# A change to a kernel

A Trainium2 kernel in raw Bass. Each change is traced through the code before it is run; then its result is given, and at the end why.

## The kernel

This version passes the check below. Parts that the changes do not touch are left out, as marked.

~~~python
import math
from contextlib import ExitStack
import concourse.bass as bass
import numpy as np
from concourse import mybir
F32 = mybir.dt.float32
ALU = mybir.AluOpType
ACT = mybir.ActivationFunctionType
AX = mybir.AxisListType
RMAX = bass.bass_isa.ReduceOp.max
P = 128
STOP = 6
class Engines:
# ... lines 14 to 18 left out
    def sem(self, name):
        return self.ctx.enter_context(self.nc.semaphore(name))
    def stage(self, name):
        for e in self.ORDER[1:]:
            self.progress[e] = self.sem(f"{name}_{e}_done")
            self.count[e] = 0
    def do(self, engine, what, *waits, tell=True):
        step = [[w for w in waits if w is not None], what, None, 1]
        self.queue[engine].append(step)
        if not tell:
            return None
        self.count[engine] += 1
        step[2] = self.progress[engine]
        token = (self.progress[engine], self.count[engine])
        self.last[engine] = token
        return token
# ... lines 35 to 63 left out
def build(nc, D, out):
    NB, S, C = D["x_tok"].shape[1], D["x_T"].shape[2], D["x_T"].shape[0]
    SK = D["ctx_T"].shape[2]
    GB = 4
    NG = NB // GB
    GN = GB * S
    EPS = 1e-5
# ... lines 71 to 73 left out
    NEG = 1e9
    with ExitStack() as ctx:
        def sb(name, shape, dt=F32, scope=ctx):
            return scope.enter_context(nc.sbuf_tensor(name, shape, dt))
        E = Engines(nc, ctx)
        do = E.do
        ps = ctx.enter_context(nc.psum_tensor("ps", [P, 8, 512], F32))
        x_tok = sb("x_tok_sb", [P, NB, C])
        x_Tp = sb("x_T_sb", [P, NB * S + 8])
        x_T = x_Tp[:, 8:].rearrange("p (b t) -> p b t", b=NB)
        ctx_T = sb("ctx_T_sb", [P, NB, SK])
# ... lines 85 to 88 left out
        rows = sb("rows_sb", [P, 3, P])
        gates = sb("gates_sb", [P, 2, 8])
        lams = sb("lams_sb", [P, 4, D["lams"].shape[2]])
        n_mats = D["mats"].shape[1]
        mats = sb("mats_sb", [P, n_mats, P])
        picks = sb("picks_sb", [P, D["picks"].shape[1]])
        stats = sb("stats", [P, NB, 6])
        mv = sb("mv", [P, NB, 2])
        veps = sb("veps", [P, NB])
        rstd = sb("rstd", [P, NB])
        minus_half = sb("minus_half", [P, P])
        EW = max(2 * NE0 * I0 + NE0 * I0, 2 * NE1 * I1 + NE1 * I1)
        expert_w = sb("expert_w", [P, EW])
        PJ = {n: i for i, n in enumerate(PROJ)}
# ... lines 103 to 109 stand in the diff
                for h in range(2)]
        l_picks = E.dma("sync", "picks", picks[:, :], D["picks"])
        l_cols = E.dma("sync", "cols", cols[:, :], D["cols"])
        l_mats = E.dma("sync", "mats", mats[:, :, :], D["mats"])
        a_scope = ExitStack()
        decay_T = sb("decay_T", [P, 8, S], scope=a_scope)
        l_decay = E.dma("sync", "decay", decay_T[:, :, :], D["decay"])
        l_xtok = E.dma("sync", "x_tok", x_tok[:, :, :], D["x_tok"])
        l_ctx = E.dma("sync", "ctx_T", ctx_T[:, :, :], D["ctx_T"])
        l_rows = E.dma("sync", "rows", rows[:, :, :], D["rows"])
        l_gates = E.dma("sync", "gates", gates[:, :, :], D["gates"])
        l_lams = E.dma("sync", "lams", lams[:, :, :], D["lams"])
# ... lines 122 to 124 left out
        down_T = expert_w[:, 2 * n0:3 * n0].rearrange("p (e k c) -> p e k c", e=NE0, c=C)
        l_moe0 = [E.dma("sync", "gate_T", gate_T, D["gate_T"]), E.dma("sync", "up_T", up_T, D["up_T"]),
                  E.dma("sync", "down_T", down_T, D["down_T"])]
        t_half = do("gpsimd", lambda e: e.memset(minus_half[:, :], -0.5))
        t_pad = do("gpsimd", lambda e: e.memset(x_Tp[:, 0:8], 0.0))
        def group(G):
            return slice(G * GB, (G + 1) * GB)
        def layer_stats(G, ready):
# ... lines 133 to 135 left out
            for b in range(G * GB, (G + 1) * GB):
                t2 = do("vector", lambda e, b=b: e.bn_aggr(mv[:, b, :], stats[:, b, :]), t)
            g = group(G)
            t3 = do("gpsimd", lambda e: e.tensor_scalar(veps[:, g], mv[:, g, 1], EPS, None, ALU.add), t2)
            return do("gpsimd", lambda e: e.tensor_tensor(rstd[:, g], veps[:, g], minus_half[:, 0:GB], ALU.pow),
                      t3, t_half)
        def residual(G, summand, ready, times=1.0):
# ... lines 143 to 146 left out
        def normalize(G, ready, dst=None, *waits):
            dst = x_tok if dst is None else dst
            for i, b in enumerate(range(G * GB, (G + 1) * GB)):
                o = dst[:, b, :] if dst is x_tok else dst[:, i, :]
                t = do("vector", lambda e, b=b, o=o: e.tensor_scalar(
                    o, x_tok[:, b, :], mv[:, b, 0:1], rstd[:, b:b + 1], ALU.subtract, ALU.mult), ready, *waits)
            return t
        def turn(src, bank, *waits):
            for i in range(GB):
                t = do("tensor", lambda e, i=i: e.transpose(ps[:, bank, i * S:(i + 1) * S], src(i), ident),
                       *waits, l_mats, tell=i == GB - 1)
            return t
        def bank4(bank):
            return ps[:, bank, :].rearrange("p (b c) -> p b c", b=GB)
        def renew_xT(G, ready, bank, bank_free):
            t = turn(lambda i: x_tok[:, G * GB + i, :], bank, ready, bank_free)
            return do("scalar", lambda e: e.copy(x_T[:, group(G), :], bank4(bank)), t)
        def output():
            for G in range(NG):
                stores.append(E.dma("sync", f"out{G}", out[:, group(G), :], x_tok[:, group(G), :], x_done[G]))
        stores = []
        x_done = [l_xtok] * NG
        xT_done = [l_xT[G * GB // 16] for G in range(NG)]
        E.stage("retention")
# ... lines 171 to 179 stand in the diff
        small = sb("ret_small", [P, 8, NB], scope=a_scope)
        free7 = None
        qkv_ready = [[None] * 3 for _ in range(NG)]
        qk_free = [None, None]
# ... lines 184 to 190 stand in the diff
            old = group_used[G - 2] if G >= 2 else None
            rhs = x_T[:, group(G), :]
            if which == 0:
                t = do("tensor", lambda e: e.matmul(ps[:, 7, :], W("ret_q"), rhs, start=True, stop=True),
                       free7, l_proj, xT_done[G])
                for j in range(2):
                    free7 = do("scalar", lambda e, j=j: e.activation(
                        qB[:, s, j, :], ps[:, 7, :], ACT.Copy, scale=picks[:, j:j + 1]), t, old, l_picks)
            elif which == 1:
                t = do("tensor", lambda e: e.matmul(ps[:, 7, :], W("ret_k"), rhs, start=True, stop=True), free7)
                free7 = do("scalar", lambda e: e.copy(kT[:, s, :], ps[:, 7, :]), t, old)
            else:
                for i in range(GB):
# ... lines 204 to 210 stand in the diff
            G, i = divmod(b, GB)
            s = G % 2
            for q in range(2):
                g = 2 * h + q
                t = do("tensor", lambda e, g=g: e.matmul(
                    ps[:, g, 0:2 * S].rearrange("p (j t) -> p j t", j=2),
                    kT[32 * g:32 * g + 32, s, i * S:(i + 1) * S],
                    qB[32 * g:32 * g + 32, s, :, i * S:(i + 1) * S], start=True, stop=True),
                    qk_free[h], *qkv_ready[G], tell=q == 1)
            a = aT[:, u % 3, :, :, :].rearrange("p g j t -> p g (j t)")
            m = decay_T[:, 4 * h:4 * h + 4, :].rearrange("p (g j) t -> p g (j t)", g=2)
            qk_free[h] = masked[u] = do("vector", lambda e: e.tensor_tensor(
                a, ps[:, 2 * h:2 * h + 2, 0:2 * S], m, ALU.mult), t, l_decay, av_done[u - 3] if u >= 3 else None)
        def ret_values(u):
            b, h = divmod(u, 2)
# ... lines 226 to 250 stand in the diff
        n_u = 2 * NB
        for u in range(n_u + 2):
            if u < n_u:
                ret_scores(u)
            if u % 8 in (1, 2, 3) and u // 8 + 1 < NG:
                ret_project(u // 8 + 1, u % 8 - 1)
            if u >= 1 and u - 1 < n_u:
                ret_values(u - 1)
            if u % 8 == 4 and u >= 8:
                ret_turn(u // 8 - 1)
        t = ret_turn(NG - 1)
        for b in range(NB):
            t2 = do("vector", lambda e, b=b: e.bn_aggr(ymv[:, b, :], ystat[:, b, :]), t)
        mean_h, delta, dvar, v_h, y_scale, y_bias, tmp = [small[:, i, :] for i in range(7)]
        t3 = do("tensor", lambda e: e.matmul(ps[:, 6, 0:NB], headavg, ymv[:, :, 0], start=True, stop=True), t2)
        t4 = do("vector", lambda e: e.tensor_copy(mean_h, ps[:, 6, 0:NB]), t3)
        t5 = do("vector", lambda e: e.tensor_tensor(delta, ymv[:, :, 0], mean_h, ALU.subtract), t4)
        t6 = do("vector", lambda e: e.tensor_tensor(dvar, delta, delta, ALU.mult), t5)
        t7 = do("vector", lambda e: e.tensor_tensor(dvar, dvar, ymv[:, :, 1], ALU.add), t6)
        t8 = do("tensor", lambda e: e.matmul(ps[:, 6, 0:NB], headavg, dvar, start=True, stop=True), t7)
        t9 = do("vector", lambda e: e.tensor_scalar(v_h, ps[:, 6, 0:NB], EPS, None, ALU.add), t8)
        t10 = do("gpsimd", lambda e: e.tensor_tensor(tmp, v_h, minus_half[:, 0:NB], ALU.pow), t9, t_half)
        t11 = do("vector", lambda e: e.tensor_scalar(y_scale, tmp, col("gn_w"), None, ALU.mult), t10, l_cols)
        t12 = do("vector", lambda e: e.tensor_tensor(delta, mean_h, y_scale, ALU.mult), t11)
        t13 = do("vector", lambda e: e.tensor_scalar(y_bias, delta, -1.0, col("gn_b"), ALU.mult, ALU.add), t12)
        bank_free = [None] * 8
        pend = [None] * NG
        for G in range(NG + 2):
            if G < NG:
                for b in range(G * GB, (G + 1) * GB):
                    t = do("scalar", lambda e, b=b: e.activation(
                        yT[:, b, :], yT[:, b, :], ACT.Identity, scale=y_scale[:, b:b + 1],
                        bias=y_bias[:, b:b + 1]), t13)
                bank = G % 3
                for i in range(GB):
                    t2 = do("tensor", lambda e, i=i, G=G, bank=bank: e.matmul(
                        ps[:, bank, i * S:(i + 1) * S], yT[:, G * GB + i, :], W("ret_o"), start=True, stop=True),
                        t, bank_free[bank], tell=i == GB - 1)
                bank_free[bank], pend[G] = residual(G, bank4(bank), t2)
            if G >= 1 and G - 1 < NG:
                g = G - 1
                x_done[g] = normalize(g, pend[g])
                xT_done[g] = bank_free[4 + g % 2] = renew_xT(g, x_done[g], 4 + g % 2, bank_free[4 + g % 2])
        E.join()
        a_scope.close()
# ... lines 296 to 347 stand in the diff
                        free7 = do("vector", lambda e: e.tensor_scalar(
                            qT[:, s, :], ps[:, 7, :], col("xq_b"), 1.0 / (NEG * math.sqrt(8.0)),
                            ALU.add, ALU.mult), t, old)
                elif which == 1:
                    kin = ctx_T[:, group(G), :]
# ... lines 353 to 502 stand in the diff
                        x_done[G], l_rows)
                E.wait("vector", t2)
                free7, pend[G] = residual(G, bank4(7), t)
            def finish(G):
                nonlocal free7
                x_done[G] = normalize(G, pend[G])
                free7 = xT_done[G] = renew_xT(G, x_done[G], 7, free7)
            if differential:
                lam_init = 0.8 - 0.6 * math.exp(-0.3 * 4)
                lw = sb(name + "_lw", [P, 12], scope=scope)
                neg_lam = sb(name + "_neg_lam", [P, 1], scope=scope)
                sub_w = sb(name + "_sub_w", [P, 1], scope=scope)
                for a in range(2):
                    ta = do("vector", lambda e, a=a: e.tensor_tensor(
                        lw[:, 4 * a:4 * a + 4], lams[:, 2 * a, :], lams[:, 2 * a + 1, :], ALU.mult), l_lams)
                for a in range(2):
                    tb = do("vector", lambda e, a=a: e.tensor_reduce(
                        lw[:, 8 + a:9 + a], lw[:, 4 * a:4 * a + 4], AX.X, ALU.add), ta)
                tc = do("scalar", lambda e: e.activation(lw[:, 10:12], lw[:, 8:10], ACT.Exp), tb)
                td = do("vector", lambda e: e.tensor_scalar(lw[:, 8:9], lw[:, 10:11], lam_init, -1.0,
                                                            ALU.add, ALU.mult), tc)
# ... lines 524 to 551 stand in the diff
        def experts(name, G, src_T, ready, gate, up, down, NE, NI, weight, hS, sG, acc, acc_ready, w_ready, st):
            NC = NI // P
            for ex in range(NE):
                for c in range(NC):
                    k = st["k"]
                    st["k"] += 1
                    bg, bu = (k % 3) * 2, (k % 3) * 2 + 1
                    tg = do("tensor", lambda e, c=c, ex=ex, bg=bg: e.matmul(
                        ps[:, bg, :], gate[:, ex, c * P:(c + 1) * P], src_T, start=True, stop=True),
                        ready, st["free"][bg])
                    tu = do("tensor", lambda e, c=c, ex=ex, bu=bu: e.matmul(
                        ps[:, bu, :], up[:, ex, c * P:(c + 1) * P], src_T, start=True, stop=True),
                        st["free"][bu])
                    sl = k % 3
                    st["free"][bg] = ts = do("scalar", lambda e, bg=bg, sl=sl: e.activation(
                        sG[:, sl, :], ps[:, bg, :], ACT.Silu), tg, st["sg"][sl])
                    hp = (ex % 2) * NC + c
                    st["free"][bu] = st["sg"][sl] = th = do("vector", lambda e, bu=bu, sl=sl, hp=hp:
                        e.tensor_tensor(hS[:, hp, :], sG[:, sl, :], ps[:, bu, :], ALU.mult),
                        ts, tu, st["h"][ex % 2])
                if st["todo"]:
                    st["todo"].pop()()
                def down_product(ex=ex, th=th):
                    bank = 6 + st["y"] % 2
# ... lines 576 to 583 left out
                    for i in range(GB):
                        t2 = do("vector", lambda e, i=i: e.scalar_tensor_tensor(
# ... lines 586 to 591 left out
        def moe_top2():
# ... lines 593 to 599 left out
            sc = sb("moe_scalars", [P, 6, NB], scope=scope)
# ... lines 601 to 605 left out
            for G in range(NG):
# ... lines 607 to 609 left out
                free[0] = t3 = do("scalar", lambda e: e.activation(nT[:, :, :], bank4(0), ACT.Identity,
                                                                   scale=col("ln1_g"), bias=col("ln1_b")),
                                  t2, used_nT)
                for i in range(GB):
                    t4 = do("tensor", lambda e, i=i: e.matmul(ps[:, 1, i * C:(i + 1) * C], nT[:, i, :],
# ... lines 615 to 658 left out
            for G in range(NG + 1):
                if G < NG:
                    t = None
                    bank = 6 + st["y"] % 2
                    st["y"] += 1
                    for i in range(GB):
                        t = do("tensor", lambda e, i=i, G=G: e.transpose(
                            ps[:, bank, i * C:(i + 1) * C], x_T[:, G * GB + i, :], ident), st["free"][bank],
                            tell=i == GB - 1)
                    st["free"][bank] = t2 = do("vector", lambda e, G=G: e.tensor_tensor(
                        x_tok[:, group(G), :], x_tok[:, group(G), :], bank4(bank), ALU.add), t, x_done[G])
# ... lines 670 to 674 left out
                if G >= 1:
                    g = G - 1
                    x_done[g] = normalize(g, fin[g])
                    bank = 6 + st["y"] % 2
# ... lines 679 to 682 left out
        def memory():
# ... lines 684 to 710 left out
            for G in range(NG + 2):
                if G < NG:
# ... lines 713 to 718 left out
                    for i in range(GB):
                        c0 = 8 + (G * GB + i) * S
# ... lines 721 to 723 left out
                    mb = mT[:, :].unsqueeze(1).broadcast_to([P, GB, S])
# ... lines 725 to 743 left out
        def expert_choice(w1, w3, w2, l_moe1):
            scope = ExitStack()
            E.stage("choice")
            NS = NB * NE1
            K = 26
# ... lines 749 to 751 left out
            half = sb("ch_halves", [P, K + 1], scope=scope)
# ... lines 753 to 762 left out
            S_ = scS[:, :, :]
            r_ = lambda i: sm[:, i, :]
            bc = lambda x: x.unsqueeze(2).broadcast_to([P, NE1, NB])
            a1 = v(lambda e: e.tensor_reduce(r_(0), S_, AX.X, ALU.max), a)
            a2 = v(lambda e: e.tensor_reduce(r_(1), S_, AX.X, ALU.max, apply_absolute_value=True), a)
# ... lines 768 to 795 left out
            t1 = do("tensor", lambda e: e.matmul(ps[:, 2, 0:NE1], ones, r_(8), start=True, stop=True), a)
            t2 = do("tensor", lambda e: e.matmul(ps[:, 3, 0:NS], below, tied, start=True, stop=True), a)
            t3 = do("tensor", lambda e: e.matmul(ps[:, 4, 0:NS], ones, tied, start=True, stop=True), a)
            a = v(lambda e: e.tensor_scalar(r_(12), ps[:, 2, 0:NE1], -1.0, float(CAP), ALU.mult, ALU.add), t1)
            v3 = lambda ap: ap.rearrange("p (e b) -> p e b", e=NE1)
            z = v(lambda e: e.memset(wk[:, 3:5, :, :], 0.0), a)
            a = v(lambda e: e.tensor_copy(wk[:, 3, :, 1:NB], v3(ps[:, 4, 0:NS])[:, :, 0:NB - 1]), t3, z)
            src, dst, sh = 3, 4, 1
            while sh < NB:
# ... lines 805 to 807 left out
                src, dst, sh = dst, src, sh * 2
# ... lines 809 to 822 left out
            for G in range(NG + 1):
                if G < NG:
                    st["acc"] = x_done[G]
                    for l in l_moe1:
                        E.wait("tensor", l)
# ... lines 828 to 837 left out
        if STOP >= 3:
            for l in l_moe0:
                E.wait("tensor", l)
# ... lines 841 to 847 left out
        output()
        E.wait("sync", *stores)
        with nc.Block() as block:
            E.emit(block)
PROJ = ["ret_q", "ret_k", "ret_v", "ret_o", "x0_q", "x0_k", "x0_v", "x0_o", "attn_w",
        "w_write", "w_read", "x1_q", "x1_k", "x1_v", "x1_o"]
COLS = ["gn_w", "gn_b", "xq_b", "xk_b", "ln1_g", "ln1_b", "ln2_g", "ln2_b", "subln_w", "decay", "log_alpha"]
def constants(S, C):
    f = np.float32
    gam = (f(1.0) - np.exp(np.linspace(math.log(1 / 32), math.log(1 / 512), 8, dtype=f))).astype(np.float64)
    s, t = np.arange(S)[:, None], np.arange(S)[None, :]
# ... lines 859 to 865 stand in the diff
                           1).astype(f)
    return decay, mats, picks
def kernel(**inputs):
    import concourse.bacc as bacc
    from concourse.bass_utils import run_bass_kernel_spmd
    i = {k: np.asarray(v) for k, v in inputs.items()}
    B, S, C = i["x"].shape
    order = np.array([(a * 16 + 4 * g + j) * 4 + d for g in range(4) for a in range(2) for j in range(4)
                      for d in range(4)])
    decay, mats, picks = constants(S, C)
    proj = [i["L0_attn_Wq"].T, i["L0_attn_Wk"].T, i["L0_attn_Wv"].T, i["L0_attn_Wo"].T,
# ... lines 877 to 879 left out
    rep = lambda v: np.broadcast_to(np.asarray(v).reshape(1, -1), (P, np.asarray(v).size))
    cols = [i["L0_attn_gn_weight"], i["L0_attn_gn_bias"], i["L0_xattn_wq_b"], i["L0_xattn_wk_b"],
            i["L0_ffn_ln1_g"], i["L0_ffn_ln1_b"], i["L0_ffn_ln2_g"], i["L0_ffn_ln2_b"],
            np.tile(i["L1_xattn_subln_w"], 16), rep(i["L1_attn_decay"])[:, 0], rep(i["L1_attn_log_alpha"])[:, 0]]
    chunked = lambda w: w.reshape(w.shape[0], C, -1, P).transpose(3, 0, 2, 1)
    data = {
        "x_tok": i["x"].transpose(1, 0, 2), "x_T": i["x"].transpose(2, 0, 1),
        "ctx_T": i["ctx_1024"].transpose(2, 0, 1), "mask": i["mask_Bx1xSxS2_ff1"][:, 0].transpose(1, 0, 2),
# ... lines 888 to 899 left out
    for name, a in data.items():
        a = np.ascontiguousarray(a)
        arrays[name] = a
        D[name] = nc.dram_tensor(name, a.shape, mybir.dt.from_np(a.dtype), kind="ExternalInput").ap()
# ... lines 904 to 907 left out
~~~

## The check

Each version is built for the chip and then run in the instruction-level simulator with its race detector on. The run must end, and the outputs must be finite and agree with the reference within bounds. A version can fail by a data race, a semaphore race, a deadlock, NaN or inf, wrong values, a read of memory that it has not written, or a refusal by the build. The simulator fills memory that was never written with NaN and refuses most reads of bytes that still belong to an earlier tile.

## Change 1, to the kernel above

~~~diff
--- before.py
+++ after.py
@@ -103,7 +103,7 @@
         CO = {n: i for i, n in enumerate(COLS)}
         W = lambda n: proj[:, PJ[n], :]
         col = lambda n: cols[:, CO[n]:CO[n] + 1]
-        ident, headavg, diffs, causal, below, ones = [mats[:, i, :] for i in range(6)]
+        ident, headavg, diffs, causal, below, ones, mean8 = [mats[:, i, :] for i in range(7)]
         E.stage("start")
         l_proj = E.dma("sync", "proj", proj[:, :, :], D["proj"])
         l_xT = [E.dma("sync", f"x_T{h}", x_T[:, h * 16:h * 16 + 16, :], D["x_T"][:, h * 16:h * 16 + 16, :])
@@ -171,9 +171,9 @@
         NH, HD = 8, C // 8
         kT = sb("ret_kT", [P, 2, GN], scope=a_scope)
         qB = sb("ret_qB", [P, 2, 2, GN], scope=a_scope)
-        vS = sb("ret_v", [P, 2, GB, C], scope=a_scope)
+        vB = sb("ret_v", [P, 2, GB, 4, 2, 32], scope=a_scope)
+        t_zero = do("gpsimd", lambda e: e.memset(vB[:, :, :, :, :, :], 0.0))
         aT = sb("ret_aT", [P, 3, 2, 2, S], scope=a_scope)
-        yS = sb("ret_y", [P, 2, GB, C], scope=a_scope)
         yT = sb("ret_yT", [P, NB, S], scope=a_scope)
         ystat = sb("ret_ystat", [P, NB, 6], scope=a_scope)
         ymv = sb("ret_ymv", [P, NB, 2], scope=a_scope)
@@ -184,7 +184,6 @@
         y_free = [None, None]
         av_done = [None] * (2 * NB + 4)
         group_used = [None] * (NG + 1)
-        ys_used = [None, None]
         def ret_project(G, which):
             nonlocal free7
             s = G % 2
@@ -204,7 +203,12 @@
                     t = do("tensor", lambda e, i=i: e.matmul(ps[:, 7, i * S:(i + 1) * S], x_T[:, G * GB + i, :],
                                                              W("ret_v"), start=True, stop=True),
                            free7, tell=i == GB - 1)
-                free7 = do("scalar", lambda e: e.copy(vS[:, s, :, :], bank4(7)), t, old)
+                for i in range(GB):
+                    flat = vB[:, s, i, :, :, :].rearrange("p g j c -> p g (j c)")
+                    dst = bass.AP(tensor=flat.tensor, offset=flat.offset,
+                                  ap=[list(flat.ap[0]), [64, 4], [48, 2], [1, HD]])
+                    src = ps[:, 7, i * C:(i + 1) * C].rearrange("p (g j d) -> p g j d", g=4, d=HD)
+                    free7 = do("scalar", lambda e, dst=dst, src=src: e.copy(dst, src), t, old, t_zero)
             qkv_ready[G][which] = free7
         def ret_scores(u):
             b, h = divmod(u, 2)
@@ -226,25 +230,20 @@
             G, i = divmod(b, GB)
             bank = 4 + G % 2
             for n in range(4):
-                c = i * C + (4 * h + n) * HD
-                t = do("tensor", lambda e, n=n, c=c: e.matmul(
-                    ps[:, bank, c:c + HD], aT[:, u % 3, n // 2, n % 2, :],
-                    vS[:, G % 2, i, (4 * h + n) * HD:(4 * h + n + 1) * HD], start=True, stop=True),
+                g, j = 2 * h + n // 2, n % 2
+                t = do("tensor", lambda e, n=n, g=g, j=j: e.matmul(
+                    ps[32 * g:32 * g + 32, bank, i * S:(i + 1) * S], vB[:, G % 2, i, g, j, :],
+                    aT[:, u % 3, n // 2, j, :], start=j == 0, stop=j == 1),
                     masked[u], y_free[G % 2], tell=n == 3)
             av_done[u] = t
             if u % 8 == 7:
                 group_used[G] = t
-                y_free[G % 2] = y_copied[G] = do("scalar", lambda e: e.copy(yS[:, G % 2, :, :], bank4(bank)),
-                                                 t, ys_used[G % 2])
+                y_free[G % 2] = y_copied[G] = do("scalar", lambda e: e.copy(yT[:, group(G), :], bank4(bank)), t)
         masked = [None] * (2 * NB)
         y_copied = [None] * NG
         def ret_turn(G):
-            nonlocal free7
-            t = turn(lambda i: yS[:, G % 2, i, :], 7, y_copied[G], free7)
-            ys_used[G % 2] = t
-            free7 = t2 = do("scalar", lambda e: e.copy(yT[:, group(G), :], bank4(7)), t)
             for b in range(G * GB, (G + 1) * GB):
-                t3 = do("vector", lambda e, b=b: e.bn_stats(ystat[:, b, :], yT[:, b, :]), t2)
+                t3 = do("vector", lambda e, b=b: e.bn_stats(ystat[:, b, :], yT[:, b, :]), y_copied[G])
             return t3
         for w in range(3):
             ret_project(0, w)
@@ -296,52 +295,53 @@
         def cross_attention(name, differential):
             scope = ExitStack()
             E.stage(name)
-            do = E.do
-            NU = 4 if differential else 2
-            NK = 8 if differential else 4
+            NA = 2 if differential else 1
+            NK = 4 * NA
             UH = 8
             VD = 8
+            ND, NPB = 4, 6
             qT = sb(name + "_qT", [P, 2, GN], scope=scope)
             kB = sb(name + "_kB", [P, 2, NK, GB, SK], scope=scope)
-            vX = sb(name + "_vX", [SK, 2, GB, 16, VD + 1], scope=scope)
-            tS = sb(name + "_t", [P, 2, UH, SK], scope=scope)
-            rS = sb(name + "_r", [P, 3, UH, SK], scope=scope)
-            mS = sb(name + "_m", [P, 3, UH], scope=scope)
-            dS = sb(name + "_d", [P, 3, UH, SK], scope=scope)
-            pS = sb(name + "_p", [P, 3, UH, SK], scope=scope)
+            vX = sb(name + "_vX", [SK, 2, GB, 4, 4, 32], scope=scope)
+            mS = sb(name + "_m", [P, ND, UH], scope=scope)
+            dS = sb(name + "_d", [P, ND, UH, SK], scope=scope)
+            pS = sb(name + "_p", [P, NPB, UH, SK], scope=scope)
+            sums = sb(name + "_sums", [P, 2, NA, GB, 16], scope=scope)
+            coef = sb(name + "_coef", [P, 4, UH], scope=scope)
+            nS = sb(name + "_n", [P, 3, UH, SK], scope=scope)
             pT = sb(name + "_pT", [SK, 2, UH, S], scope=scope)
-            NA = 2 if differential else 1
-            rec = sb(name + "_rec", [P, NA * 16], scope=scope)
-            cS = sb(name + "_c", [P, 2, NA, GB, 16, VD], scope=scope)
             cT = sb(name + "_cT", [P, 2, GN], scope=scope)
             if differential:
-                sq = sb(name + "_sq", [P, 2, GB * 16, VD], scope=scope)
-                ms = sb(name + "_ms", [P, 2, 3, GB * 16], scope=scope)
+                cN = sb(name + "_cN", [P, 2, GN], scope=scope)
+                sq = sb(name + "_sq", [P, 2, GN], scope=scope)
+                rr = sb(name + "_rr", [P, 2, GN], scope=scope)
+                lsq = sb(name + "_lsq", [P, 2, GB, C], scope=scope)
             else:
+                tS = sb(name + "_t", [P, 2, UH, SK], scope=scope)
+                rS = sb(name + "_r", [P, 3, UH, SK], scope=scope)
                 mask = sb(name + "_mask", [P, NB, SK], scope=scope)
                 l_mask = E.dma("sync", "mask", mask[:, :, :], D["mask"])
-            t_ones = do("gpsimd", lambda e: e.memset(vX[:, :, :, :, VD:VD + 1], 1.0))
-            free7 = None
+            t_zero = do("gpsimd", lambda e: e.memset(vX[:, :, :, :, :, :], 0.0))
+            free7 = free6 = None
             ready = [[None] * 3 for _ in range(NG)]
             qk_free = [None, None]
             pt_free = None
-            av_free = None
-            qk_last = [None] * NG
-            av_last = [None] * NG
-            n_u = NU * NB
-            soft, exp_done, turned, pt_ready, av_done, d_done = [[None] * n_u for _ in range(6)]
-            c_ready = [None] * NG
-            c_used = [None, None]
-            cT_used = [None, None]
+            qk_last, av_last, c_done = [None] * NG, [None] * NG, [None] * NG
+            NW = 2 * NB
+            n_u = NA * NW
+            soft, exp_done, sum_done, p_used = [[None] * n_u for _ in range(4)]
+            n_done, turned, pt_ready, av_done = [[None] * NW for _ in range(4)]
+            cT_used, cN_used = [None, None], [None, None]
             pend = [None] * NG
-            rms_tok = [None] * NG
+            def before(tokens, i):
+                return tokens[i] if i >= 0 else None
             def project(G, which):
                 nonlocal free7
                 s = G % 2
+                old = before(qk_last, G - 2)
                 if which == 0:
                     t = do("tensor", lambda e: e.matmul(ps[:, 7, :], W(name + "_q"), x_T[:, group(G), :],
                                                         start=True, stop=True), free7)
-                    old = qk_last[G - 2] if G >= 2 else None
                     if differential:
                         free7 = do("scalar", lambda e: e.mul(qT[:, s, :], ps[:, 7, :], 0.5), t, old)
                     else:
@@ -353,150 +353,162 @@
                     kp = ps[:, 7, 0:GB * SK]
                     t = do("tensor", lambda e: e.matmul(kp, W(name + "_k"), kin, start=True, stop=True),
                            free7, l_ctx)
-                    old = qk_last[G - 2] if G >= 2 else None
+                    src = kp.rearrange("p (b k) -> p b k", b=GB)
                     for j in range(NK):
                         dst = kB[:, s, j, :, :]
-                        src = kp.rearrange("p (b k) -> p b k", b=GB)
+                        pick = picks[:, (6 if differential else 2) + j:(7 if differential else 3) + j]
                         if differential:
-                            pick = picks[:, 6 + j:7 + j]
                             free7 = do("scalar", lambda e, dst=dst, pick=pick: e.activation(
                                 dst, src, ACT.Copy, scale=pick), t, old)
                         else:
-                            pick = picks[:, 2 + j:3 + j]
-                            free7 = do("vector", lambda e, dst=dst, pick=pick: e.tensor_scalar(
-                                dst, src, col("xk_b"), pick, ALU.add, ALU.mult), t, old)
+                            bias = kbias[:, j:j + 1]
+                            free7 = do("scalar", lambda e, dst=dst, pick=pick, bias=bias: e.activation(
+                                dst, src, ACT.Identity, scale=pick, bias=bias), t, old, t_kbias)
                 else:
                     for i in range(GB):
                         t = do("tensor", lambda e, i=i: e.matmul(
                             ps[0:SK, 7, i * C:(i + 1) * C], ctx_T[:, G * GB + i, :], W(name + "_v"),
                             start=True, stop=True), free7, l_ctx, tell=i == GB - 1)
-                    old = av_last[G - 2] if G >= 2 else None
-                    dst = vX[:, s, :, :, 0:VD].rearrange("p b h d -> p (b h) d")
-                    src = ps[0:SK, 7, :].rearrange("p (b h d) -> p (b h) d", b=GB, d=VD)
+                    old = before(av_last, G - 2)
+                    for i in range(GB):
+                        flat = vX[:, s, i, :, :, :].rearrange("p g j c -> p g (j c)")
+                        dst = bass.AP(tensor=flat.tensor, offset=flat.offset,
+                                      ap=[list(flat.ap[0]), [128, 4], [40, 4], [1, VD]])
+                        src = ps[0:SK, 7, i * C:(i + 1) * C].rearrange("p (g j d) -> p g j d", g=4, d=VD)
+                        if differential:
+                            free7 = do("scalar", lambda e, dst=dst, src=src: e.copy(dst, src), t, old, t_zero)
+                        else:
+                            bias = rows[0:SK, 0, :].rearrange("p (g j d) -> p g j d", g=4, d=VD)
+                            free7 = do("vector", lambda e, dst=dst, src=src, bias=bias: e.tensor_tensor(
+                                dst, src, bias, ALU.add), t, old, t_zero, l_rows)
+                ready[G][which] = free7
+            def scores(w):
+                b, half = divmod(w, 2)
+                G, i = divmod(b, GB)
+                s = G % 2
+                for att in range(NA):
+                    u = w * NA + att
+                    bp = 2 * (u % 2)
+                    for q in range(2):
+                        g = 2 * half + q
+                        t = do("tensor", lambda e, g=g, q=q, bp=bp, att=att: e.matmul(
+                            ps[:, bp + q, 0:4 * SK].rearrange("p (j k) -> p j k", j=4),
+                            qT[32 * g:32 * g + 32, s, i * S:(i + 1) * S],
+                            kB[32 * g:32 * g + 32, s, 4 * att:4 * att + 4, i, :], start=True, stop=True),
+                            qk_free[u % 2], *ready[G], tell=q == 1)
+                    if half == 1 and i == GB - 1:
+                        qk_last[G] = t
+                    sc = ps[:, bp:bp + 2, 0:4 * SK].rearrange("p g (j k) -> p g j k", j=4)
+                    v = u % ND
+                    m = mS[:, v, :]
                     if differential:
-                        free7 = do("scalar", lambda e: e.copy(dst, src), t, old, t_ones)
+                        t2 = do("vector", lambda e, m=m, sc=sc: e.tensor_reduce(m, sc, AX.X, ALU.max), t)
+                        mb = m.rearrange("p (g j k) -> p g j k", g=2, k=1).broadcast_to([P, 2, 4, SK])
+                        soft[u] = qk_free[u % 2] = do("vector", lambda e, v=v, sc=sc, mb=mb: e.tensor_tensor(
+                            dS[:, v, :, :].rearrange("p (g j) k -> p g j k", g=2), sc, mb, ALU.subtract),
+                            t2, before(exp_done, u - ND))
                     else:
-                        bias = rows[0:SK, 0:1, :].broadcast_to([SK, GB, C])
-                        free7 = do("vector", lambda e: e.tensor_tensor(
-                            vX[:, s, :, :, 0:VD].rearrange("p b h d -> p b h d"),
-                            ps[0:SK, 7, :].rearrange("p (b h d) -> p b h d", b=GB, d=VD),
-                            bias.rearrange("p b (h d) -> p b h d", d=VD), ALU.add), t, old, t_ones, l_rows)
-                ready[G][which] = free7
-            def scores(u):
-                b, r = divmod(u, NU)
+                        mk = mask[:, b:b + 1, :].unsqueeze(1).broadcast_to([P, 2, 4, SK])
+                        qk_free[u % 2] = t2 = do("vector", lambda e, sc=sc: e.tensor_tensor(
+                            tS[:, u % 2, :, :].rearrange("p (g j) k -> p g j k", g=2), sc, mk, ALU.mult),
+                            t, l_mask)
+                        flat = tS[:, u % 2, :, :].rearrange("p h k -> p (h k)")
+                        t3 = do("vector", lambda e: e.scalar_tensor_tensor(
+                            rS[:, u % 3, :, :].rearrange("p h k -> p (h k)"), flat, 0.0, flat,
+                            ALU.is_equal, ALU.subtract), t2, before(soft, u - 3))
+                        t4 = do("vector", lambda e: e.tensor_reduce(m, rS[:, u % 3, :, :], AX.X, ALU.min), t3)
+                        soft[u] = do("gpsimd", lambda e: e.tensor_tensor(
+                            dS[:, v, :, :], rS[:, u % 3, :, :], m.unsqueeze(2).broadcast_to([P, UH, SK]),
+                            ALU.subtract), t4, before(exp_done, u - ND))
+            def exponentials(w):
+                for u in range(w * NA, (w + 1) * NA):
+                    exp_done[u] = do("scalar", lambda e, u=u: e.activation(
+                        pS[:, u % NPB, :, :], dS[:, u % ND, :, :], ACT.Exp, scale=1.0 if differential else -NEG),
+                        soft[u], before(p_used, u - NPB))
+            def normalizers(w):
+                b, half = divmod(w, 2)
                 G, i = divmod(b, GB)
-                half, att = r % 2, r // 2
-                s = G % 2
-                for q in range(2):
-                    g = 2 * half + q
-                    t = do("tensor", lambda e, g=g: e.matmul(
-                        ps[:, g, 0:4 * SK].rearrange("p (j k) -> p j k", j=4),
-                        qT[32 * g:32 * g + 32, s, i * S:(i + 1) * S],
-                        kB[32 * g:32 * g + 32, s, 4 * att:4 * att + 4, i, :], start=True, stop=True),
-                        qk_free[half], *ready[G], tell=q == 1)
-                if r == NU - 1 and i == GB - 1:
-                    qk_last[G] = t
-                sc = ps[:, 2 * half:2 * half + 2, 0:4 * SK].rearrange("p g (j k) -> p g j k", j=4)
-                v3 = u % 3
-                if differential:
-                    t2 = do("vector", lambda e: e.tensor_reduce(mS[:, v3, :], sc, AX.X, ALU.max), t,
-                            soft[u - 3] if u >= 3 else None)
-                    m = mS[:, v3, :].rearrange("p (g j k) -> p g j k", g=2, k=1).broadcast_to([P, 2, 4, SK])
-                    soft[u] = qk_free[half] = do("vector", lambda e: e.tensor_tensor(
-                        dS[:, v3, :, :].rearrange("p (g j) k -> p g j k", g=2), sc, m, ALU.subtract),
-                        t2, exp_done[u - 3] if u >= 3 else None)
+                n = w % 3
+                for att in range(NA):
+                    u = w * NA + att
+                    l = sums[:, G % 2, att, i, 8 * half:8 * half + 8]
+                    ts = do("vector", lambda e, u=u, l=l: e.tensor_reduce(l, pS[:, u % NPB, :, :], AX.X, ALU.add),
+                            exp_done[u], before(c_done, G - 2))
+                c0, c1 = coef[:, w % 2, :], coef[:, 2 + w % 2, :]
+                old = before(turned, w - 3)
+                tr = do("vector", lambda e: e.reciprocal(c0, l), ts, before(n_done, w - 2))
+                if not differential:
+                    p0 = pS[:, w % NPB, :, :]
+                    p_used[w] = n_done[w] = do("gpsimd", lambda e: e.tensor_tensor(
+                        nS[:, n, :, :], p0, c0.unsqueeze(2).broadcast_to([P, UH, SK]), ALU.mult), tr, old)
                 else:
-                    mk = mask[:, b:b + 1, :].unsqueeze(1).broadcast_to([P, 2, 4, SK])
-                    qk_free[half] = t2 = do("vector", lambda e: e.tensor_tensor(
-                        tS[:, u % 2, :, :].rearrange("p (g j) k -> p g j k", g=2), sc, mk, ALU.mult), t, l_mask)
-                    flat = tS[:, u % 2, :, :].rearrange("p h k -> p (h k)")
-                    t3 = do("vector", lambda e: e.scalar_tensor_tensor(
-                        rS[:, v3, :, :].rearrange("p h k -> p (h k)"), flat, 0.0, flat,
-                        ALU.is_equal, ALU.subtract), t2, soft[u - 3] if u >= 3 else None)
-                    t4 = do("vector", lambda e: e.tensor_reduce(mS[:, v3, :], rS[:, v3, :, :], AX.X, ALU.min), t3)
-                    m = mS[:, v3, :].unsqueeze(2).broadcast_to([P, UH, SK])
-                    soft[u] = do("gpsimd", lambda e: e.tensor_tensor(dS[:, v3, :, :], rS[:, v3, :, :], m,
-                                                                     ALU.subtract),
-                                 t4, exp_done[u - 3] if u >= 3 else None)
-            def exponentials(u):
-                exp_done[u] = do("scalar", lambda e: e.activation(
-                    pS[:, u % 3, :, :], dS[:, u % 3, :, :], ACT.Exp, scale=1.0 if differential else -NEG),
-                    soft[u], turned[u - 3] if u >= 3 else None)
-            def turn_p(u):
+                    p1, p2 = pS[:, (2 * w) % NPB, :, :], pS[:, (2 * w + 1) % NPB, :, :]
+                    l1 = sums[:, G % 2, 0, i, 8 * half:8 * half + 8]
+                    tc = do("vector", lambda e: e.scalar_tensor_tensor(c1, l1, neg_lam[:, 0:1], c0,
+                                                                       ALU.mult, ALU.mult), tr, t_lam)
+                    t = do("gpsimd", lambda e: e.tensor_tensor(
+                        nS[:, n, :, :], p2, c1.unsqueeze(2).broadcast_to([P, UH, SK]), ALU.mult), tc, old)
+                    t = do("gpsimd", lambda e: e.tensor_tensor(nS[:, n, :, :], nS[:, n, :, :], p1, ALU.add), t)
+                    p_used[2 * w] = p_used[2 * w + 1] = n_done[w] = t
+            def turn_p(w):
                 nonlocal pt_free
                 for h in range(UH):
                     t = do("tensor", lambda e, h=h: e.transpose(
-                        ps[0:SK, 4 + h // 4, (h % 4) * S:(h % 4 + 1) * S], pS[:, u % 3, h, :], ident),
-                        exp_done[u], pt_free, tell=h == UH - 1)
-                turned[u] = t
-                pt_free = pt_ready[u] = do("scalar", lambda e: e.copy(
-                    pT[:, u % 2, :, :].rearrange("p (g h) q -> p g (h q)", g=2), ps[0:SK, 4:6, :]),
-                    t, av_done[u - 2] if u >= 2 else None)
-            def values(u):
-                nonlocal av_free
-                b, r = divmod(u, NU)
+                        ps[0:SK, 4 + h // 4, (h % 4) * S:(h % 4 + 1) * S], nS[:, w % 3, h, :], ident),
+                        n_done[w], pt_free, tell=h == UH - 1)
+                turned[w] = t
+                pt_free = pt_ready[w] = do("scalar", lambda e: e.copy(
+                    pT[:, w % 2, :, :].rearrange("p (g h) q -> p g (h q)", g=2), ps[0:SK, 4:6, :]),
+                    t, before(av_done, w - 2))
+            def values(w):
+                nonlocal free6
+                b, half = divmod(w, 2)
                 G, i = divmod(b, GB)
-                half, att = r % 2, r // 2
                 for n in range(UH):
-                    h = 8 * half + n
-                    c = (att * 16 + h) * (VD + 1)
-                    t = do("tensor", lambda e, n=n, h=h, c=c: e.matmul(
-                        ps[:, 6, c:c + VD + 1], pT[:, u % 2, n, :], vX[:, G % 2, i, h, :], start=True, stop=True),
-                        pt_ready[u], av_free, tell=n == UH - 1)
-                av_done[u] = t
-                if r < NU - 1:
-                    return
-                if i == GB - 1:
+                    g, j = 2 * half + n // 4, n % 4
+                    t = do("tensor", lambda e, n=n, g=g, j=j: e.matmul(
+                        ps[32 * g:32 * g + 32, 6, i * S:(i + 1) * S], vX[:, G % 2, i, g, j, :],
+                        pT[:, w % 2, n, :], start=j == 0, stop=j == 3), pt_ready[w], free6, tell=n == UH - 1)
+                av_done[w] = t
+                if half == 1 and i == GB - 1:
                     av_last[G] = t
-                o = ps[:, 6, 0:NA * 16 * (VD + 1)].rearrange("p (a h d) -> p a h d", a=NA, d=VD + 1)
-                t1 = do("vector", lambda e: e.reciprocal(
-                    rec[:, :].rearrange("p (a h) -> p a h", a=NA), o[:, :, :, VD]), t, c_ready[G - 1] if G else None)
-                rb = rec[:, :].rearrange("p (a h d) -> p a h d", a=NA, d=1).broadcast_to([P, NA, 16, VD])
-                av_free = t2 = do("vector", lambda e: e.tensor_tensor(
-                    cS[:, G % 2, :, i, :, :], o[:, :, :, 0:VD], rb, ALU.mult), t1, c_used[G % 2])
-                c_ready[G] = t2
-                if i == GB - 1 and differential:
-                    rms(G)
+                    free6 = c_done[G] = do("scalar", lambda e: e.copy(cT[:, G % 2, :], ps[:, 6, :]),
+                                           t, cT_used[G % 2])
+                    if not differential:
+                        return
+                    s = G % 2
+                    l1 = sums[:, s, 0, :, :].rearrange("p b h -> p (b h)").unsqueeze(2).broadcast_to(
+                        [P, GB * 16, VD])
+                    tl = do("vector", lambda e: e.scalar_tensor_tensor(
+                        lsq[:, s, :, :].rearrange("p b (h d) -> p (b h) d", d=VD), l1, EPS, l1,
+                        ALU.mult, ALU.mult), cN_used[s])
+                    tq = do("gpsimd", lambda e: e.tensor_tensor(sq[:, s, :], cT[:, s, :], cT[:, s, :], ALU.mult),
+                            c_done[G], cN_used[s])
+                    c_done[G] = tq
+                    lsq_done[G] = tl
+            lsq_done = [None] * NG
             def rms(G):
-                s = G % 2
-                a1 = cS[:, s, 0, :, :, :].rearrange("p b h d -> p (b h d)")
-                a2 = cS[:, s, 1, :, :, :].rearrange("p b h d -> p (b h d)")
-                t = do("vector", lambda e: e.scalar_tensor_tensor(a1, a2, neg_lam[:, 0:1], a1,
-                                                                  ALU.mult, ALU.add), c_ready[G], t_lam)
-                t2 = do("vector", lambda e: e.tensor_tensor(
-                    sq[:, s, :, :].rearrange("p h d -> p (h d)"), a1, a1, ALU.mult), t)
-                t3 = do("vector", lambda e: e.tensor_reduce(ms[:, s, 0, :], sq[:, s, :, :], AX.X, ALU.add), t2)
-                t4 = do("vector", lambda e: e.tensor_scalar(ms[:, s, 1, :], ms[:, s, 0, :], 1.0 / VD, EPS,
-                                                            ALU.mult, ALU.add), t3)
-                rms_tok[G] = do("gpsimd", lambda e: e.tensor_tensor(ms[:, s, 2, :], ms[:, s, 1, :],
-                                                                    minus_half[:, 0:GB * 16], ALU.pow), t4)
-            def scale_rms(G):
-                s = G % 2
-                a1 = cS[:, s, 0, :, :, :].rearrange("p b h d -> p (b h) d")
-                rb = ms[:, s, 2, :].unsqueeze(2).broadcast_to([P, GB * 16, VD])
-                c_ready[G] = do("vector", lambda e: e.tensor_tensor(a1, a1, rb, ALU.mult), rms_tok[G])
-            def context_turn(G):
-                nonlocal free7
-                if differential:
-                    scale_rms(G)
-                s = G % 2
-                src = cS[:, s, 0, :, :, :].rearrange("p b h d -> p b (h d)")
-                t = turn(lambda i: src[:, i, :], 7, c_ready[G], free7)
-                c_used[s] = t
-                if differential:
-                    free7 = do("scalar", lambda e: e.activation(cT[:, s, :], ps[:, 7, :], ACT.Copy,
-                                                                scale=sub_w[:, 0:1]), t, t_sub, cT_used[s])
-                else:
-                    free7 = do("scalar", lambda e: e.copy(cT[:, s, :], ps[:, 7, :]), t, cT_used[s])
-                return free7
-            def context_out(G, ready):
                 nonlocal free7
                 s = G % 2
+                t = do("tensor", lambda e: e.matmul(ps[:, 7, :], mean8, sq[:, s, :], start=True, stop=False),
+                       c_done[G], free7, tell=False)
                 for i in range(GB):
                     t = do("tensor", lambda e, i=i: e.matmul(
-                        ps[:, 7, i * C:(i + 1) * C], cT[:, s, i * S:(i + 1) * S], W(name + "_o"),
-                        start=True, stop=True), ready, free7, tell=i == GB - 1)
-                cT_used[s] = t
+                        ps[:, 7, i * S:(i + 1) * S], lsq[:, s, i, :], ident, start=False, stop=i == GB - 1),
+                        lsq_done[G], tell=i == GB - 1)
+                free7 = t = do("scalar", lambda e: e.activation(rr[:, s, :], ps[:, 7, :], ACT.Ln), t, cN_used[s])
+                t = do("scalar", lambda e: e.activation(rr[:, s, :], rr[:, s, :], ACT.Exp, scale=-0.5), t)
+                c_done[G] = do("vector", lambda e: e.scalar_tensor_tensor(
+                    cN[:, s, :], cT[:, s, :], sub_w[:, 0:1], rr[:, s, :], ALU.mult, ALU.mult), t, t_sub, cN_used[s])
+            def context_out(G):
+                nonlocal free7
+                s = G % 2
+                src = cN if differential else cT
+                for i in range(GB):
+                    t = do("tensor", lambda e, i=i: e.matmul(
+                        ps[:, 7, i * C:(i + 1) * C], src[:, s, i * S:(i + 1) * S], W(name + "_o"),
+                        start=True, stop=True), c_done[G], free7, tell=i == GB - 1)
+                cT_used[s] = cN_used[s] = t
                 b = rows[:, (2 if differential else 1):(3 if differential else 2), :].broadcast_to([P, GB, C])
                 g = group(G)
                 t2 = do("gpsimd", lambda e: e.tensor_tensor(x_tok[:, g, :], x_tok[:, g, :], b, ALU.add),
@@ -524,28 +536,33 @@
                 t_lam = do("vector", lambda e: e.tensor_tensor(neg_lam[:, :], lw[:, 8:9], lw[:, 11:12], ALU.add), td)
                 t_sub = do("vector", lambda e: e.tensor_scalar(sub_w[:, :], col("subln_w"), 1.0 - lam_init, None,
                                                                ALU.mult))
-            for w in range(3):
-                project(0, w)
-            per = NU * GB
-            LP, LV = 2, 3
-            ct = {}
-            for u in range(n_u + per):
-                if u < n_u:
-                    scores(u)
-                if 1 <= u <= n_u:
-                    exponentials(u - 1)
-                j, G = u % per, u // per
-                if j in (1, 2, 3) and G + 1 < NG and u < n_u:
+            else:
+                kbias = sb(name + "_kbias", [P, 4], scope=scope)
+                t_kbias = do("vector", lambda e: e.tensor_scalar(kbias[:, :], picks[:, 2:6], col("xk_b"), None,
+                                                                 ALU.mult))
+            for k in range(3):
+                project(0, k)
+            per = 2 * GB
+            LT, LV = 2, 3
+            for w in range(NW + per + LV):
+                j, G = w % per, w // per
+                if w < NW:
+                    scores(w)
+                if LT <= w < NW + LT:
+                    turn_p(w - LT)
+                if w < NW:
+                    exponentials(w)
+                if j in (1, 2, 3) and G + 1 < NG and w < NW:
                     project(G + 1, j - 1)
-                if LP <= u < n_u + LP:
-                    turn_p(u - LP)
-                if LV <= u < n_u + LV:
-                    values(u - LV)
-                if G >= 1 and j == 5 and G - 1 < NG:
-                    ct[G - 1] = context_turn(G - 1)
+                if 1 <= w <= NW:
+                    normalizers(w - 1)
+                if LV <= w < NW + LV:
+                    values(w - LV)
+                if differential and G >= 1 and j == 4 and G - 1 < NG:
+                    rms(G - 1)
                 if G >= 1 and j == 6 and G - 1 < NG:
-                    context_out(G - 1, ct[G - 1])
-                if G >= 1 and j == 7:
+                    context_out(G - 1)
+                if (G >= 1 and j == 7) and G - 1 < NG:
                     finish(G - 1)
             E.join()
             scope.close()
@@ -859,7 +876,8 @@
     decay = np.stack([np.where(t >= s, g ** np.maximum(t - s, 0), 0.0) for g in gam], 1).astype(f)
     p = np.arange(P)
     headavg = (p[:, None] // 16 == p[None, :] // 16) / 16.0
-    mats = np.stack([np.eye(P), headavg, np.maximum(t - 1 - s, 0), (t > s) & (s > 0), s < t, np.ones((P, P))],
+    mats = np.stack([np.eye(P), headavg, np.maximum(t - 1 - s, 0), (t > s) & (s > 0), s < t, np.ones((P, P)),
+                     (p[:, None] // 8 == p[None, :] // 8) / 8.0],
                     1).astype(f)
     picks = np.concatenate([(p[:, None] % 32) // 16 == np.arange(2), (p[:, None] % 32) // 8 == np.arange(4),
                             (p[:, None] % 32) // 4 == np.arange(8), np.broadcast_to(np.arange(8), (P, 8))],
~~~

### Trace

1. Hunks in order.
- `mean8` becomes the seventh slice of `mats`.
- `vS` becomes a zeroed, padded `vB`, and `yS` goes.
- `ys_used` goes.
- The V evacuation becomes four copies through a hand-built AP.
- `ret_values` writes the transposed result into bank 4 or 5, and `ret_turn` loses its bank-7 transposes.
- Cross attention has new buffers (`vX` padded, `dS` 4 slots, `pS` 6, `nS` 3, `sums`, `coef`, `cN`, `sq`, `rr`, `lsq`), score banks chosen by `u % 2`, normalization before the transpose, an accumulating bank 6, RMS through bank 7, `kbias`, and a new loop schedule.
- `constants` gains the seventh matrix.

2. `mean8`: `n_mats = D["mats"].shape[1]` sizes the tile, and the stack now has 7 entries. The matrix is symmetric with blocks of 8 and value 1/8. Index 6 exists and `l_mats` loads it.

3. Does the padded V land correctly? One (s, i) block of `vB` is 4×64 elements. Steps `[64,4],[48,2],[1,16]` put j=0 at 0..15 and j=1 at 48..63, which is offset 16 inside the second 32 columns. The highest offset is 192+48+15=255, inside the block. The zeros come from `t_zero`, which every copy awaits. Partitions step through dim 0 only.

4. `ret_values`, u=0: b=0, h=0, n=0,1 give g=0, j=0,1; n=2,3 give g=1. Output is `ps[32 * g:32 * g + 32, bank, i*S:...]`, with lhsT [128,32] and rhs [128,S]. Does one group's start clear another open group? The Trainium skill's PSUM page says a start clears the whole bank in the written quadrants only. Each pair (j=0 start, j=1 stop) is adjacent, so no other group in that quadrant is open. Earlier columns keep their data. The result is channel on partitions, token on columns, exactly the layout `yT` had after the old transpose.

5. The removed `ret_turn` waits: `bn_stats` now waits `y_copied[G]`. For G=0 the copy is emitted at u=8 and `ret_turn(0)` at u=12; G=7's copy comes at u=64, before the final `ret_turn(NG - 1)`. (NB is 32 from the two halves of 16, so NG=8.) Bank reuse waits `y_free[G % 2]`. `vB` reuse: project(G+1,2) at u=8G+3 reads `group_used[G-1]`, set at u=8G. All tokens exist.

6. Cross-attention K. Non-differential: pick*src + `kbias`, with kbias = pick*xk_b, equals the old (src+b)*pick. `t_kbias` lists no DMA waits. Are `picks` and `cols` loaded? Retention's scalar copies awaited `l_picks` and t11 awaited `l_cols`. The vector chain follows both, so the data are in place.

7. `vX`: steps `[128,4],[40,4],[1,8]` reach 384+120+7=511 of 512, head j at offset 8j in its 32 columns. Writes wait `t_zero` and `av_last[G-2]`. For project(G+1,2) at w=8G+3, `av_last[G-1]` is set when values(8G-1) is emitted at w=8G+2. It is one iteration ahead.

8. Scores. Differential w=0 uses u=0 in banks 0,1 and u=1 in banks 2,3; u=2 waits `qk_free[0]`=soft[0]. Are the lambdas in the att loop late-bound? The differential ones bind `g,q,bp,att,m,sc,v`; the other branch uses `u` and `v` freely but NA=1 runs it once. `dS` slot u%4 waits exp_done[u-4]. The `rS` reuse waits soft[u-3], which also covers `mS`, reused at distance 4.

9. `pS`: exponentials(w) waits p_used[u-6]. Differential u-6 belongs to w-3, whose normalizers were emitted in iteration w-2. Non-differential it is w-6. The vector sums precede the gpsimd products through `tr`, so p_used covers them too.

10. `normalizers`: after the att loop `l` is the last att, so c0=1/l2 when differential, c1=l1*(-lam)/l2, and n=p1+c1*p2. That is l1 times the old difference. `nS` slot w%3 waits turned[w-3], emitted at iteration w-1. `coef` waits n_done[w-2]. The second gpsimd instruction waits on the first.

11. turn_p(w) at iteration w+2 uses n_done[w] from w+1. Its scalar copy waits av_done[w-2], emitted at w+1. values(w) at w+3 uses pt_ready[w]. Every token named is already emitted when used, so following emission order meets no cyclic wait.

12. Bank 6: four matmuls j=0..3 per quadrant, start at 0, adjacent. Head 4g+j reaches partitions 32g+8j..+7, the ordering `W(name + "_o")` expects. Non-target partitions get sums with zeros. After i=3, half=1, `free6` is the scalar copy, and the next group's matmuls wait for it.

13. RMS: the true variance needs mean(o²)+EPS*l1² on the scaled o. `lsq` is EPS*l1² by token; matmul against `ident` transposes it onto channels. The opening `mean8` matmul covers all 512 columns with start=True, so the four start=False ones add to set bits. `rr`=exp(-0.5 ln) is the inverse root; the l1 factor cancels. The argument is positive since l1≥1.

14. Reuse in RMS: `sq`, `lsq`, `rr`, `cN` wait cN_used[s]. For G the writes begin at w=8G+10, and context_out(G-2) was emitted at 8G-2. `lsq` reads `sums` after `tr` had already made vector wait for `ts`. `sums` reuse at 8G+1 waits c_done[G-2], which by 8G-4 names the `cN` write. Bank 7 passes along `free7` through project, rms, context_out and finish.

15. Tail: NW=64, the range ends at w=74. values(63) is at 66, rms(7) at 68, context_out(7) at 70, finish(7) at 71. At w=72 j restarts with G=9 and nothing repeats.

16. Legality: gpsimd touches SBUF only; each new vector instruction has at most one PSUM tensor; outputs start at partitions 0/32/64/96. The zeroing memsets name six-dimensional but fully contiguous tiles; whether the builder folds the dimensions is not shown. Buffers grow by tens of KiB at most, and the value of SK is in no printed line and the expert sizes are in left-out lines, so no total can be formed.

17. Weighing: no ordering gap, bad index or wrong algebra was met. The riskiest new access is the quadrant-wise accumulation in bank 6, closed by `start=j == 0, stop=j == 3` with adjacent matmuls and `free6`. The remaining doubt is the builder's treatment of the memsets and the unseen space total. A pass is expected.

Verdict before the run: it passes the check (chance of passing: 77 in 100).

### Result

The version passed the check.

## Why change 1 passed

A near version was refused by the build:

~~~text
AssertionError: matmul: the stationary operand (lhsT) lowers to [[128, 128], [1, 16], [0, 8]], which must be a [K, M] pattern with exactly one free dimension (got 3 dims including the partition dim); slice or rearrange lhsT so its free dims merge (the compiler back end: "RHS AP can only have one free dimension")
  line 868, in build: E.emit(block)
  line 63, in emit: blocks(body(name))
  line 56, in run: ins = what(eng)
  line 496, in <lambda>: t = do("tensor", lambda e, i=i, wide=wide: e.matmul(
~~~

From that version to this one:

~~~diff
--- before.py
+++ after.py
@@ -316,5 +316,5 @@
                 sq = sb(name + "_sq", [P, 2, GN], scope=scope)
                 rr = sb(name + "_rr", [P, 2, GN], scope=scope)
-                lsq = sb(name + "_lsq", [P, 2, GB, 16], scope=scope)
+                lsq = sb(name + "_lsq", [P, 2, GB, C], scope=scope)
             else:
                 tS = sb(name + "_t", [P, 2, UH, SK], scope=scope)
@@ -478,8 +478,9 @@
                         return
                     s = G % 2
-                    l1 = sums[:, s, 0, :, :]
+                    l1 = sums[:, s, 0, :, :].rearrange("p b h -> p (b h)").unsqueeze(2).broadcast_to(
+                        [P, GB * 16, VD])
                     tl = do("vector", lambda e: e.scalar_tensor_tensor(
-                        lsq[:, s, :, :].rearrange("p b h -> p (b h)"), l1.rearrange("p b h -> p (b h)"), EPS,
-                        l1.rearrange("p b h -> p (b h)"), ALU.mult, ALU.mult), cN_used[s])
+                        lsq[:, s, :, :].rearrange("p b (h d) -> p (b h) d", d=VD), l1, EPS, l1,
+                        ALU.mult, ALU.mult), cN_used[s])
                     tq = do("gpsimd", lambda e: e.tensor_tensor(sq[:, s, :], cT[:, s, :], cT[:, s, :], ALU.mult),
                             c_done[G], cN_used[s])
@@ -493,7 +494,6 @@
                        c_done[G], free7, tell=False)
                 for i in range(GB):
-                    wide = lsq[:, s, i, :].unsqueeze(2).broadcast_to([P, 16, VD])
-                    t = do("tensor", lambda e, i=i, wide=wide: e.matmul(
-                        ps[:, 7, i * S:(i + 1) * S], wide, ident, start=False, stop=i == GB - 1),
+                    t = do("tensor", lambda e, i=i: e.matmul(
+                        ps[:, 7, i * S:(i + 1) * S], lsq[:, s, i, :], ident, start=False, stop=i == GB - 1),
                         lsq_done[G], tell=i == GB - 1)
                 free7 = t = do("scalar", lambda e: e.activation(rr[:, s, :], ps[:, 7, :], ACT.Ln), t, cN_used[s])
~~~

The easiest place to break was the new RMS product that adds EPS times the squared row sum to every channel. Each of 16 head sums must reach 8 channels, and the value enters a matmul as the stationary operand.

The near version widened it at the matmul: `wide = lsq[:, s, i, :].unsqueeze(2).broadcast_to([P, 16, VD])`. With 2 × 4 × 16 = 128 elements per row, that lowers to the message's `[[128, 128], [1, 16], [0, 8]]`. Steps 1 and 0 cannot merge into one free dimension. The rule, "exactly one free dimension" for lhsT, comes from the build message, which quotes the compiler back end.

Here `lsq` is allocated as `[P, 2, GB, C]`, and the vector instruction does the widening: it reads `l1` with `broadcast_to([P, GB * 16, VD])` and writes real elements. `lsq[:, s, i, :]` is then 128 adjacent elements, one free dimension, and the product with `ident` transposes them.

The other new stationary operands, among them `vB[:, G % 2, i, g, j, :]`, `vX[:, G % 2, i, g, j, :]`, `mean8` and the slices of `cN`, also have one free dimension. Accumulation holds because `mean8` opens bank 7 over all 512 columns with `start=True` and the four later products use `start=False`.

On a chip. No chip run of this version is shown, and a pass in the simulator leaves that open.

The trace in hindsight. Step 13 decided the arithmetic of the RMS product: `mean8` covers all 512 columns, and `lsq` goes through `ident` onto channels. Step 16 is incomplete: it checks gpsimd memory, PSUM inputs and start partitions, but not the free dimensions of a stationary operand, where the near version was refused. The trace expected the pass without closing that risk.

The result settles the doubts step 16 left open: the build accepts the six-dimensional memsets of `vB` and `vX`, and the allocations fit, though the value of SK is in no printed line. Those two points had rested on left-out lines or unseen builder behaviour.

To carry over. When a change feeds a broadcast or rearranged view to a matmul as lhsT, write out its lowered pattern and check that the free dimensions merge into one; here the repeat had to be written to memory first.
